# A change to a kernel

A Trainium2 kernel in raw Bass for eight cores. Each change is traced through the code before it is run; then its result is given, and at the end why.

## The inputs

From the reference program:

~~~python
kernel_name = 'mk_decoder_preln_d2_seqx_r8_15be74'
~~~

The reference program's inputs, by name, type and shape, before any split over the cores:

~~~text
x: float32 [4, 256, 256]
ctx_1024: float32 [4, 256, 128]
L0_attn_w_q: float32 [256, 256]
L0_attn_w_k: float32 [256, 256]
L0_attn_w_v: float32 [256, 256]
L0_attn_w_o: float32 [256, 256]
L0_xattn_in_proj_w: float32 [256, 128]
L0_xattn_conv_w: float32 [256, 1, 4]
L0_xattn_conv_b: float32 [256]
L0_xattn_x_proj_w: float32 [40, 256]
L0_xattn_dt_proj_w: float32 [256, 8]
L0_xattn_dt_proj_b: float32 [256]
L0_xattn_A_log: float32 [256, 16]
L0_xattn_D: float32 [256]
L0_ffn_c_fc: float32 [256, 1024]
L0_ffn_c_proj: float32 [256, 1024]
L1_attn_key: float32 [2, 256, 256]
L1_attn_value: float32 [2, 256, 256]
L1_attn_Wqkv: float32 [768, 256]
L1_attn_Wproj: float32 [256, 256]
L1_attn_bproj: float32 [256]
L1_xattn_Wq: float32 [256, 2048]
L1_xattn_Wk: float32 [128, 2048]
L1_xattn_Wv: float32 [128, 2048]
L1_xattn_Wo: float32 [2048, 256]
L1_xattn_gq: float32 [128]
L1_xattn_gk: float32 [128]
L1_ffn_wg: float32 [32, 256]
L1_ffn_w1: float32 [32, 256, 96]
L1_ffn_v1: float32 [32, 256, 96]
L1_ffn_w2: float32 [32, 96, 256]
~~~

## The kernel

This version passes the check below. Parts that the changes do not touch are left out, as marked.

~~~python
from contextlib import ExitStack
import concourse.bass as bass
from concourse import mybir
F32 = mybir.dt.float32
BF16 = mybir.dt.bfloat16
I32 = mybir.dt.int32
F32R = mybir.dt.float32r
ALU = mybir.AluOpType
ACT = mybir.ActivationFunctionType
AX = mybir.AxisListType
P = 128
B, S, D = 4, 256, 256
T = B * S // P
KD = D // P
TOK = B * S
CD = 128
H, HD = 16, 16
NS, DR, TAPS = 16, 8, 4
# ... lines 19 to 21 left out
NCORES = 8
OH = H // B
OW = OH * HD
WAC = 3 * OW
XH, XD = 16, 128
XW = XH * XD
E, EF, TOPK = 32, 96, 8
GE = 4
NG = E // GE
GW = GE * EF
GT = GW // P
EPS = 1e-5
SBANKS = (0, 1)
DECAY_BANKS = (6, 7)
C_BANK = 3
PAIRS = P // (2 * HD)
WO_BANKS = (4, 5, 0, 1)
GATED_BANKS = (0, 1, 4, 5)
XP_BANKS = (6, 4)
DT_BANKS = ((7, 6), (5, 4))
QK_BANKS = (0, 1, 2, 3, 0, 1, 2, 0)
V_BANKS = (0, 1, 1, 2)
CONTEXT_BANKS = ((6, 7), (2, 3))
KT_BANKS = (4, 5, 4, 5, 2, 3, 2, 3)
XN_BANKS = {2: (0, 1, 6, 7), 3: (0, 1, 2, 3)}
MAGIC = 1.5 * 2.0 ** 23
UNITS = ((0, 0), (0, 2), (0, 1), (0, 3), (1, 0), (1, 1), (1, 2), (1, 3))
ROOT_BITS = 0x5F1FFFF9
ROOT_STEP1, ROOT_PART = 2.38924456, 0.703952253
ROOT_STEP2 = (10 / (3 * ROOT_PART ** 2), 5 / ROOT_PART ** 4)
ROOT_FACTOR = ROOT_PART ** 5 * 3 / 8
NEG = -1e30
CPC = TAPS + 3 + NS
CREDIT = 4
PIECES = 4
FIRST = [0, 0]
for step in range(1, 2 * NS):
# ... lines 59 to 64 stand in the diff
    def __init__(self, eng, sem):
        self.eng, self.sem, self.n = eng, sem, 0
    def __call__(self, ins):
        ins.then_inc(self.sem, 1)
        self.n += 1
        self.eng.wait_ge(self.sem, self.n)
def decoder(nc, a, out, b_scratch):
    with ExitStack() as ctx:
        def sb(name, shape, dt=F32):
            return ctx.enter_context(nc.sbuf_tensor(name, shape, dt))
        def sem(name):
            return ctx.enter_context(nc.semaphore(name))
        bank = [ctx.enter_context(nc.psum_tensor(f"bank{i}", [P, 512], F32)) for i in range(8)]
        X = sb("X", [P, T, D])
        XN = sb("XN", [P, T, D])
        ATT = XN
        XNT = sb("XNT", [P, KD, TOK])
        XQ = XNT[:, 0, :].bitcast(BF16).rearrange("p (t e) -> p t e", t=T)
        XQT = XNT[:, 1, :].bitcast(BF16).rearrange("p (k n) -> p k n", k=KD)
        identf = sb("identf", [P, P])
        identb = sb("identb", [P, P], BF16)
        onesf = sb("onesf", [P, P])
        causal = sb("causal", [P, P], BF16)
        own_ = sb("own", [P, 8 + PAIRS])
        stats = sb("stats", [P, T, 6])
        mv = sb("mv", [P, T, 2])
        nv = sb("nv", [P, T])
        ny = sb("ny", [P, T])
        nt = sb("nt", [P, T])
        ni = sb("ni", [P, T], I32)
        mhalf = sb("mhalf", [P, T // 2])
        minus_magic = sb("minus_magic", [P, 1])
        QK = sb("QK", [P, 2, KD, TOK])
        QT, KT = QK[:, 0], QK[:, 1]
        ATTN = sb("ATTN", [P, 4224])
        V = ATTN[:, 0:2176].rearrange("p (t h d) -> p t h d", t=T, h=H)
        SBC = ATTN[:, 3200:4224]
        PR = sb("PR", [P, 2, 2, S])
        PT = sb("PT", [P, 2, 2, 2, P])
        mx = sb("mx", [P, 4, 2])
        rden = sb("rden", [P, 2, H])
        W0 = QT
        comb = sb("comb", [P, NS])
        absW = sb("absW", [P, 4 + 2 * PIECES])
        swi = sb("swi", [P, 6])
        sw = sb("sw", [P, 6])
        am = sb("am", [P, T])
        si = sb("si", [P, T])
        sx = sb("sx", [P, T])
        co = sb("co", [P, T])
        cq = sb("cq", [P, 4])
        CTXP = sb("CTXP", [P, B * CSEG])
        CTX = CTXP.rearrange("p (b l) -> p b l", b=B)
        CF = sb("CF", [P, KD, F])
        CPT = sb("CPT", [P, KF, D], BF16)
        pch_xpw = sb("pch_xpw", [P, KD, CPC + P])
        pch, xpw = pch_xpw[:, :, 0:CPC], pch_xpw[:, :, CPC:]
        WA = sb("WA", [P, KD, WAC])
        WP = sb("WP", [P, KD, D])
        bp = sb("bp", [1, D])
        g2 = sb("g2", [P, 1])
        gqk_wg = sb("gqk_wg", [P, 2 + KD * E])
        gqk, wg = gqk_wg[:, 0:2], gqk_wg[:, 2:].rearrange("p (k e) -> p k e", k=KD)
        UD = sb("UD", [P, 2, KD, TOK])
        U, DT = UD[:, 0], UD[:, 1]
        DTU = sb("DTU", [P, KD, TOK])
# ... lines 131 to 136 stand in the diff
        KV3 = sb("KV3", [2 * OW, TOK])
        QS = CPT[:].rearrange("p k n -> p (k n)").bitcast(F32)[:, 0:B * P].rearrange("p (b q) -> p b q", b=B)
        ATO = sb("ATO", [P, B * OH, HD])
        XO = sb("XO", [P, D])
        XNO = sb("XNO", [P, D])
        XT = sb("XT", [P, KD, P])
        rdo = sb("rdo", [P, B * OH])
        VV = ATTN[:, 0:2 * XW].rearrange("p (t n) -> p t n", t=2)
        WKV = QK[:].rearrange("p a k n -> p (a k n)").rearrange("p (w n) -> p w n", w=2)
        KTC = QK[:].rearrange("p a k n -> p (a k n)").rearrange("p (h s) -> p h s", h=XH)
        WO = UD[:].rearrange("p a k n -> p (a k n)").rearrange("p (h n) -> p h n", h=XH)
        QTC = sb("QTC", [P, XH, P])
        q_words = QTC[:].rearrange("p h q -> p (h q)")
        QO = X[:].rearrange("p t e -> p (t e)").rearrange("p (h b q) -> p h b q", h=OH, b=B)
        KRAW = [q_words, Y[:].rearrange("p k n -> p (k n)")]
        sqj = sb("sqj", [P, 2, 512])
        OT = sb("OT", [P, 2, 2, P])
        SG = QTC[:].rearrange("p h q -> p (h q)")[:, 0:2 * GW].rearrange("p (s n) -> p s n", s=2)
        HE = PR[:].rearrange("p a j s -> p (a j s)")[:, 0:2 * GW].rearrange("p (s n) -> p s n", s=2)
        HT3 = PT[:].rearrange("p a b c d -> p (a b c d)")[:, 0:2 * GW].rearrange("p (s n) -> p s n", s=2)
        ssk, rk = sb("ssk", [P, 2 * XH]), sb("rk", [P, 2 * XH])
        ssq, rs = sb("ssq", [P, XH]), sb("rs", [P, XH])
        nwt, nwi = sb("nwt", [P, 2 * XH]), sb("nwi", [P, 2 * XH], I32)
        nb, den, xrd = sb("nb", [P, 4, 2]), sb("den", [P, XH]), sb("xrd", [P, XH])
        GL, GS, GR = sb("GL", [P, E]), sb("GS", [P, E]), sb("GR", [P, E])
        gw, gm, top8 = sb("gw", [P, E]), sb("gm", [P, 2]), sb("top8", [P, TOPK])
        turn = ExitStack()
        def shared(name, shape, dt=F32):
            return turn.enter_context(nc.sbuf_tensor(name, shape, dt))
        SEL = shared("SEL", [P, NS, P], F32R)
        QTO = shared("QTO", [P, KD, TOK])
        CP = shared("CP", [P, KF, D])
        da_mem = shared("da_mem", [P, KD * TOK])
        scan_mem = shared("scan_mem", [P, KD * TOK])
        PROD = shared("PROD", [P, 2, 2 * KD, S])
        XRH = shared("XRH", [P, TOK], F32R)
        W0T = shared("W0T", [P, 4, KD, D], BF16)
# ... lines 174 to 176 left out
        W0f, T2f = (x.rearrange("p k n -> p (k n)") for x in (W0, PROD[:].rearrange("p a g l -> p (a g l)").rearrange(
# ... lines 178 to 180 left out
        BROWS = (q_words[:, TOK:TOK + 512], q_words[:, TOK + 512:2 * TOK], da_mem[:, 0:512], da_mem[:, 512:TOK])
# ... lines 182 to 193 left out
        T2 = PROD[:].rearrange("p a g l -> p (a g l)").rearrange("p (k n) -> p k n", k=KD)
# ... lines 195 to 207 left out
                     XN[:].rearrange("p t e -> p (t e)"), X[:].rearrange("p t e -> p (t e)")):
            WE.append(dead[:, 0:GWORDS])
        WE = [w.rearrange("p (w k n) -> p w k n", w=2, k=KD) for w in WE]
        W2 = [w.rearrange("p (i e) -> p i e", e=D) for w in (W2A[:], CF[:].rearrange("p k n -> p (k n)"), KRAW[1])]
        together = (("inw", "pch_xpw"), ("own", "dtw"), ("cf", "cp"), ("wa", "wp", "bp", "gqk_wg"), ("we5", "we6"), ("w2_1", "w2_2"))
        group = {n: g for g in together for n in g}
        first = {n: group.get(n, (n,))[0] for n in a}
        whole = {n: 16 * len(group.get(n, (n,))) for n in a}
        load_sems = {n: sem(f"load_{n}") for n in a if first[n] == n}
        load = {n: load_sems[first[n]] for n in a}
        consts = sem("consts")
        own_v, own_s, own_p = sem("own_v"), sem("own_s"), sem("own_p")
        block = ctx.enter_context(nc.Block())
        names = {}
        def ev(name):
            if name not in names:
                names[name] = sem(name)
            return names[name]
        RL = U.rearrange("p k n -> p (k n)").rearrange("p (s f) -> p s f", s=2)
        SQ = DT.rearrange("p k n -> p (k n)").rearrange("p (s f) -> p s f", s=2)
        QZ = DTU[:, 0, :].bitcast(BF16).rearrange("p (s f) -> p s f", s=2)
        HT = DTU[:, 1, :].bitcast(BF16).rearrange("p (s k n) -> p s k n", s=2, k=KF)
        @block.sync
        def _(sp):
            def get(name, dst):
                sp.dma_start(dst, a[name]).then_inc(load[name], 16)
            get("inw", inw[:])
            get("pch_xpw", pch_xpw[:])
            get("xa", X[:, 0:T // 2, :])
            get("ctxT", CTX[:, :, TAPS - 1:])
            get("w0", W0.rearrange("p k n -> p (k n)").rearrange("p (j k o) -> p j k o", j=4, k=KD))
            get("xb", X[:, T // 2:, :])
            get("own", own_[:])
            get("dtw", dtw[:])
            get("cf", CF[:])
            get("cp", CP[:])
            get("wa", WA[:])
            get("wp", WP[:])
            get("bp", bp[:])
            get("gqk_wg", gqk_wg[:])
            for c in range(2):
                half = slice(c * 512, c * 512 + 512)
                sp.wait_ge(ev("b_out"), c + 1)
                sp.dma_start(b_scratch[:, half], XRB[2 * NS:3 * NS, half]).then_inc(ev("b_saved"), 16)
                sp.wait_ge(ev("b_saved"), 16 * c + 16)
                for m in range(c * NS, c * NS + NS):
                    n = m % NS
                    if m == 2:
                        sp.wait_ge(ev("conv_mm"), 4)
                    if m >= len(BROWS):
                        sp.wait_ge(ev("dbu"), m - len(BROWS) + 1)
                    sp.dma_start(BROWS[m % len(BROWS)], b_scratch[n:n + 1, half].broadcast_to([P, 512])
                                 ).then_inc(ev("b_row%d" % (m % len(BROWS))), 16)
            parts = QK[:].rearrange("p a k (b n) -> p (a k) b n", b=B)
            for name, batches in (("wkv_a", slice(0, B - 1)), ("wkv_b", slice(B - 1, B))):
                sp.wait_ge(ev("s_mm0"), CREDIT + H * batches.stop)
                get(name, parts[:, :, batches, :])
            sp.wait_ge(ev("gated_t"), B)
            get("wq", WQ[:])
            sp.wait_ge(ev("qz"), T)
            get("wo", WO)
            sp.wait_ge(ev("pj_mm"), T)
            get("we4", WE[4])
            sp.wait_ge(ev("xn_t"), 8)
            get("we5", WE[5])
            get("we6", WE[6])
            sp.wait_ge(ev("kv_mm3"), 2)
            sp.wait_ge(ev("q_mm3"), 2)
            for g in range(4):
                get("we%d" % g, WE[g])
            get("w2_0", W2[0])
            sp.wait_ge(ev("s_mm3"), 8)
            get("we7", WE[7])
            sp.wait_ge(ev("kt_mm"), XH // 2)
            get("w2_1", W2[1])
            get("w2_2", W2[2])
            for name in load:
                sp.wait_ge(load[name], whole[name])
            sp.wait_ge(ev("own_path"), 5)
            sp.dma_start(out, XO[:]).then_inc(ev("stored"), 16)
            sp.wait_ge(ev("stored"), 16)
        @block.gpsimd
        def _(pool):
            own = Own(pool, own_p)
            pool.sem_inc(ev("y_acc"), CREDIT)
            def const(ins):
                ins.then_inc(consts, 1)
            own(pool.memset(identf[:], 0.0))
            own(pool.affine_select(out=identf[:], in_=identf[:], compare_op=ALU.not_equal, fill=1.0, base=0,
                                   pattern=[[-1, P]], channel_multiplier=1))
            own(pool.memset(onesf[:], 1.0))
            const(pool.tensor_copy(identb[:], identf[:]))
            own(pool.memset(causal[:], 0.0))
# ... lines 301 to 308 left out
                for j in range(TAPS):
                    ins = pool.tensor_scalar(TAPW[:, k, j, :], inw[:, k, :], pch[:, k, j:j + 1], 1.0, ALU.mult, ALU.mult)
                ins.then_inc(ev("tapw"), 1)
            own(pool.memset(mhalf[:], -0.5))
            own(pool.memset(minus_magic[:], -MAGIC))
            def root(n, y, v):
                pool.wait_ge(ev("var"), n)
                pool.tensor_tensor(y, v, mhalf[:, 0:v.shape[-1]], ALU.pow).then_inc(ev("root"), 1)
            lo, hi = slice(0, T // 2), slice(T // 2, T)
            root(1, ny[:, lo], nv[:, lo])
            pool.wait_ge(load["own"], whole["own"])
            own(pool.tensor_copy(DTWS[:], dtw[:]))
            for group in (1, 3):
                part = slice(2 * NS * group, 2 * NS * (group + 1))
                pool.tensor_tensor(DTWS[part, :], dtw[part, :], DTWS[part, :].bitcast(F32), ALU.subtract
                                   ).then_inc(ev("dtws"), 1)
                pool.wait_ge(ev("dtws"), 1 + group // 2)
            def scale_diagonal(c):
                ts = slice(c * T // 2, (c + 1) * T // 2)
                pool.wait_ge(ev("si"), c + 1)
                pool.tensor_tensor(DIAG[:, ts], identf[:].unsqueeze(1).broadcast_to([P, T // 2, P]),
                                   si[:, ts].unsqueeze(2).broadcast_to([P, T // 2, P]), ALU.mult).then_inc(ev("diag"), 1)
            scale_diagonal(0)
            root(2, ny[:, hi], nv[:, hi])
            def scale_w0(j):
                pool.tensor_scalar(T2f[:, j * KD * D:(j + 1) * KD * D], W0f[:, j * KD * D:(j + 1) * KD * D],
                                   sw[:, j:j + 1], MAGIC, ALU.mult, ALU.add).then_inc(ev("w0_scaled"), 1)
            pool.wait_ge(ev("scales"), 1)
            for j in range(4):
                scale_w0(j)
            scale_diagonal(1)
            def scan_inputs(m):
                half = state_half(m)[1]
                pool.wait_ge(ev("b_row%d" % (m % len(BROWS))), 16 * (m // len(BROWS) + 1))
                if m >= 2:
                    pool.wait_ge(ev("scan"), CREDIT + 2 * (m - 2) + KD)
                pool.tensor_tensor(DBU[m % 2], DTU[:, :, half],
# ... lines 346 to 357 stand in the diff
            for m in range(2 * NS):
                if m + 2 < 2 * NS:
                    scan_inputs(m + 2)
                if m == 6:
                    step, half = DT[:, :, 512:], slice(512, TOK)
                    pool.wait_ge(ev("a_neg"), 2)
                    pool.wait_ge(ev("dt_ln"), 2)
                    pool.tensor_tensor(step, step, TL[1], ALU.add).then_inc(ev("dt_sum"), 1)
                    pool.wait_ge(ev("dt_sum"), 2)
# ... lines 367 to 372 stand in the diff
            root(6, ny[:, hi], nv[:, hi])
            for i in range(T):
                pool.wait_ge(ev("sq_round"), i + 1)
                pool.tensor_scalar(co2[:, i:i + 1], rm[:, i:i + 1], 1.0 / 255.0, swi[:, 5:6], ALU.mult, ALU.mult)
                if i >= 2:
                    pool.wait_ge(ev("qz_t"), i - 1)
                pool.tensor_scalar(QZ[:, i % 2, :], SQ[:, i % 2, :], -MAGIC, 1.0, ALU.add, ALU.mult
                                   ).then_inc(ev("qz"), 1)
                pool.wait_ge(ev("norm_root"), 1)
                t, q = i // 4, i % 4
                keys = KRAW[t][:, q * 512:q * 512 + 512].rearrange("p (h d) -> p h d", h=4)
                norms = rk[:, t * XH + 4 * q:t * XH + 4 * q + 4].unsqueeze(2).broadcast_to([P, 4, XD])
                pool.tensor_tensor(keys, keys, norms, ALU.mult).then_inc(ev("kn"), 1)
                if i == 5:
                    pool.wait_ge(ev("w_hi"), 1)
                    pool.tensor_tensor(WA2[1][:], WA[:], WA2[0][:].bitcast(F32), ALU.subtract).then_inc(ev("w_lo"), 1)
            root(7, ny[:, lo], nv[:, lo])
            root(8, ny[:, hi], nv[:, hi])
            root(9, ny[:, 0:1], nv[:, 0:1])
            root(10, ny[:, 0:1], nv[:, 0:1])
        @block.scalar
        def _(act):
            for name in ("exp0", "pt0"):
                act.sem_inc(ev(name), CREDIT)
            act.preload_act_table(ACT.Silu)
            for k in range(KD):
                act.wait_ge(ev("tap_t"), k + 1)
                act.activation(TAPT[:, k].rearrange("p j n -> p (j n)"), bank[k][:], ACT.Copy).then_inc(ev("tapt"), 1)
            def conv_out(c, k):
                act.wait_ge(ev("conv_mm"), 2 * c + k + 1)
                act.activation(U[:, k, c * 512:c * 512 + 512], bank[4 + k][:], ACT.Silu,
                               bias=pch[:, k, TAPS:TAPS + 1]).then_inc(ev("u"), 1)
            def w0_magnitude(j):
                js = slice(j * KD * D, (j + 1) * KD * D)
                act.activation(absJ[0][:, js], W0f[:, js], ACT.Abs, accum_out=absW[:, j:j + 1]).then_inc(ev("abs_w"), 1)
            def x_rows(c):
                act.wait_ge(ev("xp_mm"), c + 1)
                act.activation(XRH[:, c * 512:c * 512 + 512], bank[XP_BANKS[c]][:], ACT.Copy).then_inc(ev("x_hi"), 1)
                act.activation(XRB[2 * NS:4 * NS, c * 512:c * 512 + 512], bank[XP_BANKS[c]][2 * NS:4 * NS, :], ACT.Copy
# ... lines 412 to 443 left out
            def skip_product(c):
                act.wait_ge(ev("sbc"), c + 1)
                for k in range(KD):
                    ins = act.activation(Y[:, k, c * 512:c * 512 + 512], U[:, k, c * 512:c * 512 + 512], ACT.Copy,
                                         scale=pch[:, k, TAPS + 1:TAPS + 2])
                ins.then_inc(ev("y_init"), 1)
# ... lines 450 to 479 left out
            def exponentials(b, u):
                g, nk = H * b + u, 1 + u % 2
                act.wait_ge(ev("mx0"), g + 1)
                act.wait_ge(ev("t_mm0"), CREDIT + g - 1)
# ... lines 484 to 488 left out
            def probs_out(b, u):
                g, nk = H * b + u, 1 + u % 2
                act.wait_ge(ev("t_mm0"), CREDIT + g + 1)
                act.wait_ge(ev("o_mm0"), CREDIT + g - 1)
                act.activation(PT[:, u % 2, :, 0:nk, :], bank[2][:].rearrange(
                    "p (j k q) -> p j k q", j=2, k=2)[:, :, 0:nk, :], ACT.Copy).then_inc(ev("pt0"), 1)
            def decay(m):
                n, half = state_half(m)
                if n == 0:
                    act.wait_ge(ev("dt_sum"), m // NS + 1)
                for k in range(KD):
                    act.wait_ge(ev("scan"), CREDIT + 2 * m + k - 1)
                    act.activation(DECAY[k][:].rearrange("p (b l) -> p b l", b=2)[:, :, 1:],
                                   DT[:, k, half].rearrange("p (b l) -> p b l", b=2)[:, :, 1:],
# ... lines 503 to 520 left out
            def key_rows(n):
# ... lines 522 to 524 left out
                if n >= PAIRS:
                    act.wait_ge(ev("s_mm0"), CREDIT + 2 * (n - PAIRS) + 2)
# ... lines 527 to 537 left out
            for m in range(1, 2 * NS):
# ... lines 539 to 542 left out
                    if g >= 1:
                        probs_out((g - 1) // H, (g - 1) % H)
                    if g % 2 == 0 and g // 2 + 2 < H // 2 * B:
                        key_rows(g // 2 + 2)
                    if g == FIRST[m] and m > 1:
                        decay(m)
                if m == 2:
                    exponential(1)
                elif m == 3:
                    act.preload_act_table(ACT.Ln)
                    logarithm(1)
                    act.preload_act_table(ACT.Exp)
                elif m == 4:
                    skip_product(1)
            probs_out(B - 1, H - 1)
            def context(u):
                t, q = UNITS[u]
                act.wait_ge(ev("cv_mm"), u + 1)
                act.activation(VV[:, t, q * 512:q * 512 + 512], bank[CONTEXT_BANKS[u % 2][1]][:], ACT.Copy)
                act.activation(KRAW[t][:, q * 512:q * 512 + 512], bank[CONTEXT_BANKS[u % 2][0]][:], ACT.Copy
                               ).then_inc(ev("ck_out"), 1)
                act.wait_ge(ev("ck_out"), u + 1)
                for j in range(4):
                    h = 4 * q + j
                    ins = act.activation(sqj[:, j % 2, j // 2 * XD:(j // 2 + 1) * XD], KRAW[t][:, h * XD:(h + 1) * XD],
                                         ACT.Square, accum_out=ssk[:, t * XH + h:t * XH + h + 1])
                ins.then_inc(ev("ssk"), 1)
                act.wait_ge(ev("ssk"), u + 1)
            act.preload_act_table(ACT.Silu)
            act.wait_ge(ev("o_mm0"), CREDIT + 16 * B)
            context(0)
            act.wait_ge(ev("scales"), 2)
            for raw, j in ((CP, 5), (CF, 4)):
                act.activation(raw[:], raw[:], ACT.Copy, scale=sw[:, j:j + 1], bias=MAGIC).then_inc(ev("ffn_scaled"), 1)
            act.wait_ge(ev("xq_t"), 3)
            act.activation(XQT[:, 0, :], bank[0][:].bitcast(BF16), ACT.Copy).then_inc(ev("xqt"), 1)
            context(1)
# ... lines 580 to 592 stand in the diff
                                   scale=ny[:, t:t + 1], bias=nt[:, t:t + 1]).then_inc(ev("sz"), 1)
            gates(0)
            ternary(1)
            gates(1)
            context(2)
            context(3)
            def high(L, half):
                for n in (2 * half, 2 * half + 1):
                    act.wait_ge(ev("xn_t"), 4 * (L - 2) + n + 1)
                    act.activation(XN2[0][:, n % 2, n // 2 * 512:n // 2 * 512 + 512], bank[XN_BANKS[L][n]][:], ACT.Copy
                                   ).then_inc(ev("xn_hi"), 1)
            act.wait_ge(ev("gated"), B)
            for u in range(4, 7):
                context(u)
            high(2, 0)
            context(7)
            for i in range(T + 2):
                if i == 3:
                    act.wait_ge(load["wa"], whole["wa"])
                    act.activation(WA2[0][:], WA[:], ACT.Copy).then_inc(ev("w_hi"), 1)
                if i < T:
                    act.wait_ge(ev("fc_mm"), i + 1)
                    if i >= 2:
                        act.wait_ge(ev("qz"), i - 1)
                    for c in range(2):
                        ins = act.activation(RL[:, i % 2, c * 512:c * 512 + 512], bank[2 * (i % 2) + c][:], ACT.Relu,
                                             scale=swi[:, 4:5])
                    ins.then_inc(ev("relu"), 1)
                    act.wait_ge(ev("relu"), i + 1)
                    act.activation(SQ[:, i % 2, :], RL[:, i % 2, :], ACT.Square).then_inc(ev("square"), 1)
                    if i == 0:
                        high(2, 1)
                if i >= 2:
                    t = i - 2
                    act.wait_ge(ev("qz_t"), t + 1)
                    if t >= 2:
                        act.wait_ge(ev("pj_mm"), t - 1)
# ... lines 630 to 720 left out
        def _(dve):
            own = Own(dve, own_v)
            def inverse_root(src, mul, add, out_scale, v, y, t, i):
                c = (ROOT_FACTOR * out_scale) ** -2
                own(dve.tensor_scalar(v, src, mul * c, add * c, ALU.mult, ALU.add))
                own(dve.tensor_scalar(i, v.bitcast(I32), 1, None, ALU.arith_shift_right))
                own(dve.tensor_scalar(y.bitcast(I32), i, -1.0, float(ROOT_BITS), ALU.mult, ALU.add))
                own(dve.tensor_tensor(t, y, y, ALU.mult))
                own(dve.scalar_tensor_tensor(t, t, -1.0, v, ALU.mult, ALU.mult))
                own(dve.scalar_tensor_tensor(y, t, ROOT_STEP1, y, ALU.add, ALU.mult))
                own(dve.tensor_tensor(t, y, y, ALU.mult))
                own(dve.scalar_tensor_tensor(t, t, -1.0, v, ALU.mult, ALU.mult))
                own(dve.scalar_tensor_tensor(t, t, ROOT_STEP2[0], t, ALU.add, ALU.mult))
                return dve.scalar_tensor_tensor(y, t, ROOT_STEP2[1], y, ALU.add, ALU.mult)
# ... lines 735 to 741 left out
            def variance(n, v, src):
                dve.tensor_scalar(v, src, EPS, None, ALU.add).then_inc(ev("var"), 1)
# ... lines 744 to 761 left out
            def scale_rows(src, tiles):
                for t in tiles:
                    dve.tensor_scalar(src[:, t, :], src[:, t, :], sx[:, t:t + 1], MAGIC, ALU.mult, ALU.add
# ... lines 765 to 773 left out
            for name in ("cm", "scan", "on0"):
                dve.sem_inc(ev(name), CREDIT)
            first, second = halves
            dve.wait_ge(consts, 1)
            own(dve.tensor_tensor(comb[:], identf[:, 0:NS], identf[:, 4 * NS:5 * NS], ALU.add))
            dve.tensor_copy(SEL[:], comb[:].unsqueeze(2).broadcast_to([P, NS, P])).then_inc(ev("sel"), 1)
# ... lines 780 to 789 left out
            dve.tensor_scalar(nv[:, T // 2:], mv[:, T // 2:, 1], EPS, None, ALU.add).then_inc(ev("var"), 1)
# ... lines 791 to 797 left out
            def x_low(c):
                cs = slice(c * 512, c * 512 + 512)
                dve.wait_ge(ev("x_hi"), c + 1)
                dve.tensor_tensor(XRH[4 * NS:, cs], bank[XP_BANKS[c]][4 * NS:, :], XRH[4 * NS:, cs].bitcast(F32), ALU.subtract
                                  ).then_inc(ev("x_lo"), 1)
            def positive_part():
                for k in range(KD):
                    dve.wait_ge(ev("dt_abs"), k + 1)
                    dve.tensor_scalar(DT[:, k, 0:512], bank[DT_BANKS[0][k]][:],
                                      pch[:, k, TAPS + 2:TAPS + 3], 0.0, ALU.add, ALU.max).then_inc(ev("dt_relu"), 1)
# ... lines 808 to 822 left out
            def residue(c):
                own_half = DT[:, :, c * 512:c * 512 + 512]
                dve.wait_ge(ev("dt_exp"), c + 1)
                own(dve.tensor_scalar(TM[c], TE[c], 1.0, 1.0, ALU.add, ALU.subtract))
                own(dve.tensor_tensor(TM[c], TE[c], TM[c], ALU.subtract))
                dve.wait_ge(ev("dt_relu"), KD * (c + 1))
                return dve.tensor_tensor(own_half, own_half, TM[c], ALU.add)
            x_low(0)
            row_scales(second)
            scale_rows(XN, second)
            positive_part()
            dve.wait_ge(load["own"], whole["own"])
            own(dve.tensor_scalar(cq[:, 0:1], swi[:, 0:1], float(HD) ** -0.5, None, ALU.mult))
            own(dve.tensor_scalar(cq[:, 2:4], own_[:, 6:8], cq[:, 0:1], None, ALU.mult))
            own(dve.tensor_scalar(co[:], si[:], swi[:, 2:3], None, ALU.mult))
            own(residue(0))
            dve.wait_ge(ev("dt_ln"), 1)
            dve.tensor_tensor(DT[:, :, 0:512], DT[:, :, 0:512], TL[0], ALU.add).then_inc(ev("dt_sum"), 1)
            dve.wait_ge(ev("a_exp"), 1)
            dve.tensor_scalar(A2[:], A2[:], -1.0, None, ALU.mult).then_inc(ev("a_neg"), 1)
            dve.wait_ge(ev("dt_sum"), 1)
            dve.tensor_tensor(DTU[:, :, 0:512], DT[:, :, 0:512], U[:, :, 0:512], ALU.mult).then_inc(ev("dt_ready"), 1)
            dve.wait_ge(ev("w0_scaled"), 4)
            for i in range(2):
                queries(i)
            round_rows(0, XN, second)
            for i in range(2, 4):
                keys(i)
            x_low(1)
            def maxima(b, u):
                nk = 1 + u % 2
                sbank = bank[SBANKS[u % len(SBANKS)]]
                dve.wait_ge(ev("s_mm0"), CREDIT + H * b + u + 1)
                dve.tensor_reduce(mx[:, u % 4, :], sbank[:].rearrange("p (j k) -> p j k", j=2)[:, :, 0:nk * P],
                                  AX.X, ALU.max, negate=True).then_inc(ev("mx0"), 1)
            def scan(m):
                dve.wait_ge(ev("dbu"), m + 1)
                dve.wait_ge(ev("cm"), CREDIT + m)
                for k in range(KD):
                    dve.wait_ge(ev("da"), 2 * m + k + 1)
                    dve.tensor_tensor_scan(ST[:, k], DECAY[k][:], DBU[m % 2][:, k], 0.0, ALU.mult, ALU.add
                                           ).then_inc(ev("scan"), 1)
# ... lines 865 to 871 stand in the diff
            def attention_out(b, qt):
                dve.wait_ge(ev("o_mm0"), CREDIT + H * b + H - 1 + qt)
                if b == 0:
                    dve.wait_ge(ev("dt_ready"), 2)
                o = bank[4 + qt][:, 0:H * (HD + 1)].rearrange("p (h d) -> p h d", h=H)
                own(dve.reciprocal(rden[:, qt], o[:, :, HD]))
                dve.tensor_tensor(ATT[:, 2 * b + qt, :].rearrange("p (h d) -> p h d", h=H), o[:, :, 0:HD],
                                  rden[:, qt].unsqueeze(2).broadcast_to([P, H, HD]), ALU.mult
                                  ).then_inc(ev("on0"), 1)
            def ahead(g):
                if g < H * B:
                    maxima(g // H, g % H)
            scan(0)
            dve.wait_ge(ev("w0t"), 4)
            read_out(0)
            for i in range(4, 6):
                queries(i)
            for i in range(6, 8):
                keys(i)
            for g in units(1):
                ahead(g)
            for m in range(1, 2 * NS):
                for g in units(m + 1)[:1]:
                    ahead(g)
                scan(m)
                done = [g // H - 1 for g in units(m) if g and g % H == 0]
                for b in done:
                    attention_out(b, 0)
                for g in units(m + 1)[1:]:
                    ahead(g)
                read_out(m)
                for b in done:
                    attention_out(b, 1)
                if m == 4:
                    residue(1).then_inc(ev("a_neg"), 1)
            dve.wait_ge(ev("mean_mm"), 2)
            own(dve.tensor_scalar(swi[:, 4:6], bank[6][:, 4:6], 1.0 / (D * F), EPS, ALU.mult, ALU.max))
            dve.reciprocal(sw[:, 4:6], swi[:, 4:6]).then_inc(ev("scales"), 1)
            attention_out(B - 1, 0)
            attention_out(B - 1, 1)
            dve.wait_ge(ev("on0"), CREDIT + 2 * B)
            row_maxima(ATT, range(T))
            row_scales(range(T))
            scale_rows(ATT, range(T))
            round_rows(T, ATT, range(T))
            own(dve.tensor_scalar(co[:], si[:], swi[:, 3:4], None, ALU.mult))
            xqt_high(4)
            def shift_rows(half, tiles):
                ts = slice(tiles[0], tiles[-1] + 1)
                dve.wait_ge(ev("root"), half + 3)
                dve.scalar_tensor_tensor(nt[:, ts], mv[:, ts, 0], -1.0, ny[:, ts], ALU.mult, ALU.mult
                                         ).then_inc(ev("ln1"), 1)
            for tiles in halves:
                for i in range(tiles[0] // 2, tiles[-1] // 2 + 1):
                    dve.wait_ge(ev("wo_mm"), i + 1)
                    for j in range(2):
                        t = 2 * i + j
                        ins = dve.scalar_tensor_tensor(X[:, t, :], bank[WO_BANKS[i]][:, j * D:(j + 1) * D],
                                                       co[:, t:t + 1], X[:, t, :], ALU.mult, ALU.add)
                own(ins)
                if tiles[0]:
                    shift_rows(0, halves[0])
                sums(tiles)
                ts = slice(tiles[0], tiles[-1] + 1)
                dve.tensor_scalar(nv[:, ts], mv[:, ts, 1], EPS, None, ALU.add).then_inc(ev("var"), 1)
                if tiles[0]:
# ... lines 938 to 944 stand in the diff
                                  ).then_inc(ev("gated"), 1)
            def add_gated(batches):
                for b in batches:
                    dve.wait_ge(ev("gated_t"), b + 1)
                    ins = dve.tensor_tensor(X[:, 2 * b:2 * b + 2, :], X[:, 2 * b:2 * b + 2, :],
                                            bank[GATED_BANKS[b]][:].rearrange("p (t e) -> p t e", t=2), ALU.add)
                own(ins)
            def low(L, half):
                for n in (2 * half, 2 * half + 1):
                    part = (slice(None), n % 2, slice(n // 2 * 512, n // 2 * 512 + 512))
                    dve.wait_ge(ev("xn_hi"), 4 * (L - 2) + n + 1)
                    dve.tensor_tensor(XN2[1][part], bank[XN_BANKS[L][n]][:], XN2[0][part].bitcast(F32), ALU.subtract
                                      ).then_inc(ev("xn_lo"), 1)
            add_gated(range(B // 2))
            sums(halves[0])
            dve.tensor_scalar(nv[:, 0:T // 2], mv[:, 0:T // 2, 1], EPS, None, ALU.add).then_inc(ev("var"), 1)
            add_gated(range(B // 2, B))
            dve.wait_ge(ev("root"), 5)
            normalise("ln", halves[0])
            sums(halves[1])
            deviations(6, halves[1])
            low(2, 0)
            normalise("ln", halves[1])
            def root(src, out_scale, n, dst):
                inverse_root(src, 1.0 / XD, EPS, out_scale, src, dst, nwt[:, 0:n], nwi[:, 0:n]
                             ).then_inc(ev("norm_root"), 1)
            dve.wait_ge(load["gqk_wg"], whole["gqk_wg"])
            dve.tensor_tensor(g2[:], gqk[:, 0:1], gqk[:, 1:2], ALU.mult).then_inc(ev("own_path"), 1)
            dve.wait_ge(ev("ssk"), 8)
            root(ssk[:], 1.0, 2 * XH, rk[:])
            for i in range(T + 3):
                if i < T:
                    dve.wait_ge(ev("relu"), i + 1)
                    own(dve.tensor_reduce(rm[:, i:i + 1], RL[:, i % 2, :], AX.X, ALU.max))
                    own(dve.tensor_scalar(rm[:, i:i + 1], rm[:, i:i + 1], rm[:, i:i + 1], EPS, ALU.mult, ALU.max))
                    own(dve.reciprocal(rx[:, i:i + 1], rm[:, i:i + 1]))
                    own(dve.tensor_scalar(rx[:, i:i + 1], rx[:, i:i + 1], 255.0, None, ALU.mult))
                    dve.wait_ge(ev("square"), i + 1)
                    dve.tensor_scalar(SQ[:, i % 2, :], SQ[:, i % 2, :], rx[:, i:i + 1], MAGIC, ALU.mult, ALU.add
# ... lines 984 to 986 left out
                if i >= 3:
# ... lines 988 to 991 left out
                    elif i == T + 1:
                        deviations(7, halves[0])
                    elif i == T + 2:
# ... lines 995 to 997 left out
                    dve.scalar_tensor_tensor(X[:, t, :], bank[6 + t % 2][:, 0:D], co2[:, t:t + 1], X[:, t, :],
                                             ALU.mult, ALU.add).then_inc(ev("ffn_out"), 1)
# ... lines 1000 to 1006 left out
            dve.scalar_tensor_tensor(XO[:], X[:, 1, :], own_[:, 1:2], XO[:], ALU.mult, ALU.add).then_inc(ev("own_path"), 1)
            dve.wait_ge(ev("own_path"), 2)
            low(3, 1)
            def own_queries(c):
# ... lines 1011 to 1014 left out
                own(dve.scalar_tensor_tensor(dst, q[:, :, 1, :], own_[:, 1:2], dst, ALU.mult, ALU.add))
# ... lines 1016 to 1033 left out
            dve.tensor_tensor(ATO[:], o[:, :, 0:HD], rdo[:].unsqueeze(2).broadcast_to([P, B * OH, HD]), ALU.mult
# ... lines 1035 to 1038 left out
            own(dve.tensor_tensor(XO[:], XO[:], bank[1][:, 0:D], ALU.add))
# ... lines 1040 to 1076 left out
            own(dve.tensor_tensor(XO[:], XO[:], bank[1][:, 0:D], ALU.add))
# ... lines 1078 to 1080 left out
            dve.tensor_scalar(GL[:], bank[1][:, 0:E], gm[:, 0:1], None, ALU.add).then_inc(ev("gate_sub"), 1)
            dve.wait_ge(ev("gate_exp"), 1)
            own(dve.tensor_reduce(gm[:, 0:1], GS[:], AX.X, ALU.add))
# ... lines 1084 to 1088 left out
            own(dve.tensor_reduce(gm[:, 1:2], GS[:], AX.X, ALU.add))
            own(dve.reciprocal(gm[:, 1:2], gm[:, 1:2]))
            own(dve.tensor_scalar(gw[:], GS[:], gm[:, 1:2], None, ALU.mult))
            for g in range(NG):
# ... lines 1093 to 1097 left out
                dve.tensor_tensor(he, he, gw[:, GE * g:GE * (g + 1)].unsqueeze(2).broadcast_to([P, GE, EF]), ALU.mult
                                  ).then_inc(ev("moe_h"), 1)
            dve.wait_ge(ev("moe_y_mm"), NG)
            dve.tensor_tensor(XO[:], XO[:], bank[0][:, 0:D], ALU.add).then_inc(ev("own_path"), 1)
        @block.tensor
        def _(pe):
# ... lines 1104 to 1109 left out
            for name in ("s_mm0", "t_mm0", "o_mm0"):
                pe.sem_inc(ev(name), CREDIT)
            pe.wait_ge(consts, 1)
            def keep_clock(n, b):
                for _ in range(n):
                    mm(bank[b][:], identb[:], identb[:].unsqueeze(1).broadcast_to([P, 4, P]))
# ... lines 1116 to 1125 left out
            def conv(c, k, taps):
# ... lines 1127 to 1129 left out
                if taps[-1] == TAPS - 1:
                    ins.then_inc(ev("conv_mm"), 1)
# ... lines 1132 to 1147 left out
            def x_proj(c):
                pe.wait_ge(ev("u"), 2 * c + 2)
                for k in range(KD):
                    ins = mm(bank[XP_BANKS[c]][:], xpw[:, k, :], U[:, k, c * 512:c * 512 + 512], k == 0, k == KD - 1)
# ... lines 1152 to 1206 left out
            def scores(b, u):
# ... lines 1208 to 1213 left out
                pe.wait_ge(ev("exp0"), CREDIT + H * b + u - len(SBANKS) + 1)
# ... lines 1215 to 1220 left out
            def transposes(b, u):
                nk = 1 + u % 2
                pe.wait_ge(ev("exp0"), CREDIT + H * b + u + 1)
                pe.wait_ge(ev("pt0"), CREDIT + H * b + u)
# ... lines 1225 to 1229 left out
            def values(b, u):
                hp, qt = u // 2, u % 2
                nk = 1 + qt
                pe.wait_ge(ev("pt0"), CREDIT + H * b + u + 1)
                if hp == 0:
                    pe.wait_ge(ev("on0"), CREDIT + 2 * b - 1 + qt)
# ... lines 1236 to 1241 left out
            def c_rows(m):
                pe.wait_ge(ev("cm"), CREDIT + m)
                n, half = state_half(m)
                mm(bank[C_BANK][:], SEL[:, n, :], XRH[:, half]).then_inc(ev("c_mm"), 1)
# ... lines 1246 to 1268 left out
            for m in range(1, 2 * NS):
# ... lines 1270 to 1278 left out
            pe.wait_ge(ev("scan"), CREDIT + 2 * KD * NS)
# ... lines 1280 to 1283 left out
            def context(u):
                t, q = UNITS[u]
                if u == 0:
                    pe.wait_ge(load["wkv_a"], whole["wkv_a"])
                    pe.wait_ge(ev("scales"), 2)
                    pe.wait_ge(ev("cm"), CREDIT + 32)
                elif u > 1:
# ... lines 1291 to 1298 left out
            pe.wait_ge(ev("pt0"), CREDIT + H * B)
# ... lines 1300 to 1321 left out
            def transpose_xn(L, half):
                for k in range(KD):
                    n = 2 * half + k
                    for t in range(4):
                        if k == 0:
                            pe.wait_ge(ev("ln"), T * (L - 2) + 4 * half + t + 1)
                        ins = pe.transpose(bank[XN_BANKS[L][n]][:, t * P:(t + 1) * P],
                                           XN[:, 4 * half + t, k * P:(k + 1) * P], identf[:])
# ... lines 1330 to 1577 left out
def kernel(**inputs):
# ... lines 1579 to 1588 left out
    dt_rows, b_rows, c_rows = xp[:, :DR], xp[:, DR:DR + NS], xp[:, DR + NS:]
# ... lines 1590 to 1592 left out
    dtw = np.zeros((4, 2 * NS, D), np.float32)
    dtw[:, NS:NS + DR] = v["L0_xattn_dt_proj_w"].T
# ... lines 1595 to 1621 left out
    for core in range(NCORES):
        batch, half = divmod(core, 2)
# ... lines 1624 to 1626 left out
        own[:, half] = 1
# ... lines 1628 to 1644 left out
    b_scratch = nc.dram_tensor("b_scratch", (NS, TOK), F32, kind="Internal").ap()
    decoder(nc, aps, out, b_scratch)
# ... lines 1647 to 1649 left out
~~~

## The check

Each version is built for the chip and then run in the instruction-level simulator with its race detector on. The run must end, and the outputs must be finite and agree with the reference within bounds. A version can fail by a data race, a semaphore race, a deadlock, NaN or inf, wrong values, a read of memory that it has not written, or a refusal by the build. The simulator fills memory that was never written with NaN and refuses most reads of bytes that still belong to an earlier tile.

## Change 1, to the kernel above

~~~diff
--- before.py
+++ after.py
@@ -59,6 +59,13 @@
     FIRST.append(FIRST[-1] + (3 if step in (20, 26) else 2))
 def units(m):
     return range(FIRST[m], FIRST[m + 1]) if m < 2 * NS else range(0)
+SIDE_STEPS = (tuple(range(3, NS, 2)), tuple(range(NS + 1, 2 * NS - 4, 2)))
+SIDE_ALL = SIDE_STEPS[0] + SIDE_STEPS[1]
+FOLD_STEPS = (NS + 2, 2 * NS - 3)
+def pool_sums(m):
+    return m - len([x for x in SIDE_ALL if x < m]) + (m > FOLD_STEPS[1])
+def side_sums(m):
+    return len([x for x in SIDE_ALL if x < m])
 def state_half(m):
     return m % NS, slice(m // NS * 512, m // NS * 512 + 512)
 class Own:
@@ -131,6 +138,7 @@
         Y = sb("Y", [P, KD, TOK])
         A2 = sb("A2", [P, KD, NS])
         XRB = CPT[:].rearrange("p k n -> p (k n)").bitcast(F32)
+        SIDE = (XRB.rearrange("p (k n) -> p k n", k=KD), U[:, :, 0:512])
         DIAG = Y[:, 0, :].rearrange("p (t n) -> p t n", t=T)
         rm, rx, co2 = sb("rm", [P, T]), sb("rx", [P, T]), sb("co2", [P, T])
         V3 = sb("V3", [P, T, OH, HD + 1])
@@ -346,12 +354,31 @@
                                    BROWS[m % len(BROWS)].unsqueeze(1).broadcast_to([P, KD, 512]), ALU.mult
                                    ).then_inc(ev("dbu"), 1)
             def sum_states(m):
+                c, half = m // NS, state_half(m)[1]
+                prod = PROD[:, m % 2].rearrange("p (k b) l -> p k (b l)", k=KD)
                 pool.wait_ge(ev("cm"), CREDIT + m + 1)
-                pool.wait_ge(ev("y_acc"), CREDIT + m)
-                pool.wait_ge(ev("y_init"), m // NS + 1)
-                ys = Y[:, :, state_half(m)[1]]
-                pool.tensor_tensor(ys, ys, PROD[:, m % 2].rearrange("p (k b) l -> p k (b l)", k=KD), ALU.add
-                                   ).then_inc(ev("y_acc"), 1)
+                if m == SIDE_STEPS[0][0]:
+                    pool.wait_ge(ev("b_saved"), 32)
+                    pool.dma_start(SIDE[0], prod).then_inc(ev("y_side"), 16)
+                elif m == SIDE_STEPS[1][0]:
+                    pool.wait_ge(ev("y_init"), 2)
+                    pool.wait_ge(ev("y_side"), 16 * side_sums(m))
+                    pool.dma_start(SIDE[1], prod).then_inc(ev("y_side"), 16)
+                elif m in SIDE_ALL:
+                    pool.wait_ge(ev("y_side"), 16 * side_sums(m))
+                    pool.dma_start(SIDE[c], prod, accum_op=ALU.add).then_inc(ev("y_side"), 16)
+                else:
+                    pool.wait_ge(ev("y_acc"), CREDIT + pool_sums(m))
+                    pool.wait_ge(ev("y_init"), c + 1)
+                    pool.tensor_tensor(Y[:, :, half], Y[:, :, half], prod, ALU.add).then_inc(ev("y_acc"), 1)
+            def fold_side(m):
+                if m == FOLD_STEPS[0]:
+                    pool.wait_ge(ev("y_side"), 16 * len(SIDE_STEPS[0]) + 16)
+                    pool.dma_start(Y[:, :, 0:512], SIDE[0], accum_op=ALU.add).then_inc(ev("y_fold"), 16)
+                elif m == FOLD_STEPS[1]:
+                    pool.wait_ge(ev("y_side"), 16 * len(SIDE_ALL))
+                    pool.wait_ge(ev("y_acc"), CREDIT + pool_sums(m) + 1)
+                    pool.tensor_tensor(Y[:, :, 512:], Y[:, :, 512:], SIDE[1], ALU.add).then_inc(ev("y_acc"), 1)
             pool.wait_ge(ev("dt_ready"), 1)
             scan_inputs(0)
             scan_inputs(1)
@@ -367,6 +394,7 @@
                     pool.tensor_tensor(DTU[:, :, half], step, U[:, :, half], ALU.mult).then_inc(ev("dt_ready"), 1)
                     pool.wait_ge(ev("dt_ready"), 2)
                 sum_states(m)
+                fold_side(m)
             root(3, ny[:, lo], nv[:, lo])
             root(4, ny[:, hi], nv[:, hi])
             root(5, ny[:, lo], nv[:, lo])
@@ -580,13 +608,15 @@
             def ternary(n):
                 raw, dst = ((CP, CPT), (CF, CFR))[n]
                 act.wait_ge(ev("ffn_scaled"), n + 1)
+                if n == 0:
+                    act.wait_ge(ev("y_fold"), 16)
                 if n == 1:
                     act.wait_ge(ev("ffn_w"), 1)
                 act.activation(dst[:], raw[:], ACT.Sign, bias=minus_magic[:]).then_inc(ev("ffn_w"), 1)
             ternary(0)
             def gates(half):
                 if half == 0:
-                    act.wait_ge(ev("y_acc"), CREDIT + 32)
+                    act.wait_ge(ev("y_acc"), CREDIT + pool_sums(2 * NS))
                 act.wait_ge(ev("ln1"), half + 1)
                 for t in range(half * T // 2, (half + 1) * T // 2):
                     act.activation(T2.rearrange("p k n -> p (k n)")[:, t * D:(t + 1) * D], X[:, t, :], ACT.Silu,
@@ -865,7 +895,10 @@
             def read_out(m):
                 dve.wait_ge(ev("c_mm"), m + 1)
                 dve.wait_ge(ev("scan"), CREDIT + 2 * m + KD)
-                dve.wait_ge(ev("y_acc"), CREDIT + m - 1)
+                if m - 2 in SIDE_ALL:
+                    dve.wait_ge(ev("y_side"), 16 * side_sums(m - 1))
+                else:
+                    dve.wait_ge(ev("y_acc"), CREDIT + pool_sums(max(m - 1, 0)))
                 dve.tensor_tensor(
                     PROD[:, m % 2].rearrange("p (k b) l -> p k (b l)", k=KD), ST,
                     bank[C_BANK][:].unsqueeze(1).broadcast_to([P, KD, 512]), ALU.mult).then_inc(ev("cm"), 1)
@@ -938,7 +971,8 @@
                     shift_rows(1, halves[1])
             zs = T2.rearrange("p k n -> p (k n)").rearrange("p (b k l) -> p b k l", b=B, k=KD)
             gt = T1.rearrange("p k n -> p (k n)").rearrange("p (b k l) -> p b k l", b=B, k=KD)
-            dve.wait_ge(ev("y_acc"), CREDIT + 32)
+            dve.wait_ge(ev("y_acc"), CREDIT + pool_sums(2 * NS))
+            dve.wait_ge(ev("y_fold"), 16)
             for b in range(B):
                 dve.wait_ge(ev("sz"), 2 * b + 2)
                 dve.tensor_tensor(gt[:, b], Y[:, :, b * S:(b + 1) * S], zs[:, b], ALU.mult
~~~

### Trace

**Step 1. The diff, hunk by hunk.**
- Module level: adds SIDE_STEPS, SIDE_ALL, FOLD_STEPS, pool_sums and side_sums.
- Buffers: adds SIDE, a pair of views. SIDE[0] is XRB (the bytes of CPT as fp32) and SIDE[1] is the first half of U.
- Pool `sum_states`: some steps become DMAs from PROD into SIDE on semaphore y_side, with a wait on b_saved at the first. `fold_side` is new and uses y_fold and y_acc.
- Pool loop: calls `fold_side(m)` after `sum_states(m)`.
- Scalar `ternary(0)` gains a wait on y_fold, and `gates(0)` gets a new y_acc threshold.
- Vector `read_out` takes y_side or y_acc according to m.
- Vector gating: new y_acc threshold and a wait on y_fold.

**Step 2. The step sets.** With NS = 16, SIDE_STEPS[0] = 3, 5, 7, 9, 11, 13, 15 (seven) and SIDE_STEPS[1] = 17, 19, 21, 23, 25, 27 (six). FOLD_STEPS = (18, 29). `pool_sums(32)` = 32 − 13 + 1 = 20. Pool performs 32 − 13 = 19 tensor adds plus the fold at 29, which is 20 y_acc increments. The two final thresholds of CREDIT + 20 are therefore reachable by count.

**Step 3. y_acc inside the loop.** At m = 2 the wait is CREDIT + 2, after sums 0 and 1. At m = 4 it is CREDIT + 3, after sums 0, 1, 2. At m = 29 it is CREDIT + 16; the sum makes 17, the fold waits for `pool_sums(29) + 1` = 17 and makes 18. At m = 30, `pool_sums(30)` = 30 − 13 + 1 = 18, and at m = 31 it is 19. The chain is consistent.

**Step 4. Shapes of the new views.** XRB is sliced with `c * 512:c * 512 + 512` for c = 1, so it has at least 1024 fp32 columns, and RL's split of U (2048 words) into two slots gives F = 1024 and KF = 8. CPT is then 8 × 256 bf16 = 1024 fp32 words, and SIDE[0] is [P, 2, 512]. The product view is [P, 2, 512] as well. Accumulating DMAs are issued from GpSimd, where the Trainium skill's DMA page places them. The operands look legal.

**Step 5. Reuse of PROD by `read_out`.** At m = 5, m − 2 = 3 is a side step, so the wait is y_side ≥ 16 × side_sums(4) = 16: the DMA of step 3. At m = 6 the wait is y_acc ≥ CREDIT + pool_sums(5) = CREDIT + 4, covering sums 0, 1, 2, 4. At m = 29, step 27 is a side step: side_sums(28) = 13, so 208. At m = 31, step 29's sum is the 17th, and pool_sums(30) = 18 covers it. Each PROD slot is released before it is rewritten, provided the waits are reached.

**Step 6. Can the first side step get past its wait on b_saved?** At m = 3 Pool executes `pool.wait_ge(ev("b_saved"), 32)`. The printed producer is the sync queue:

`for c in range(2):` → `wait_ge(ev("b_out"), c + 1)` → store to b_scratch with `then_inc(ev("b_saved"), 16)` → `wait_ge(ev("b_saved"), 16 * c + 16)` → `for m in range(c * NS, c * NS + NS):` the row broadcasts.

The second store, the only one that lifts b_saved from 16 to 32, stands after all sixteen row loads of c = 0. The question becomes what those loads need.

**Step 7. The row loads of c = 0 by hand.** BROWS has four entries, and `if m >= len(BROWS): sp.wait_ge(ev("dbu"), m - len(BROWS) + 1)`.
- m = 0 to 3: no dbu wait (m = 2 waits for conv_mm 4).
- m = 4: dbu ≥ 1. m = 9: dbu ≥ 6. m = 10: dbu ≥ 7. m = 15: dbu ≥ 12.

Thus b_saved = 32 requires dbu to have reached 12.

**Step 8. How many dbu increments precede Pool's wait.** dbu is incremented in `scan_inputs`. Pool calls `scan_inputs(0)` and `scan_inputs(1)` before the loop. In the loop, m = 0 calls it for 2, m = 1 for 3, m = 2 for 4 and m = 3 for 5, each before `sum_states(m)`. On arriving at `sum_states(3)`, dbu can reach at most 6. `scan_inputs(6)`, which would make 7, belongs to trip m = 4, behind the b_saved wait on the same Pool instruction stream.

**Step 9. Both sides of the cycle.** Sync halts at row m = 10 for dbu ≥ 7, with b_saved at 16. Pool halts in `sum_states(3)` for b_saved ≥ 32, with dbu at 6. Neither stream can skip a wait. Could another engine break this? The printed code has only the sync stores as sources of b_saved and only `scan_inputs` as the source of dbu; both sequences are printed in full around these lines. Timing does not matter: even instantaneous DMAs leave sync at row 10. The cycle was absent before, because `sum_states` depended only on cm, y_acc and y_init.

**Step 10. Is an earlier stop or race possible?** Trips 0 to 2 of `sum_states` use tensor adds with thresholds equal to the old ones (CREDIT + 0, 1, 2). `read_out` 0 to 4 wait for CREDIT + 0, 0, 1, 2, 3; the old values were CREDIT − 1, 0, 1, 2, 3. No new DMA is issued before the blocked wait, so no new write to XRB or U occurs. Vector can then run ahead only to `scan(5)`; `scan(6)` needs dbu ≥ 7. `read_out(5)` itself needs y_side ≥ 16 and never gets it, so Vector stops too, and the rest of the kernel starves behind it.

**Step 11. Remaining places.** For SIDE[1], the plain DMA at 17 waits y_init 2, after both skip products read U; Pool has already issued and waited for the second DTU product at m = 6. The first-half fold at 18 waits y_side ≥ 16 × 7 + 16 = 128, the DMA of step 17 included, which is exactly eight DMAs; the last add to that half, step 14, is behind the y_acc wait of step 18's sum. `ternary(0)` writes CPT only after y_fold ≥ 16. Other uses of XRB's bytes may lie in lines left out; they do not bear on the cycle.

**Step 12. Weighing.** The counts and the PROD release chain hold up on the printed lines. The b_saved wait at m = 3 does not: it needs sync to pass rows 10 to 15, which need dbu 7 to 12 from Pool instructions placed behind that wait. This is certain on every schedule and precedes every new memory access, so the forecast is a deadlock between Pool and sync.

Verdict before the run: it deadlocks (chance of passing: 2 in 100).

### Result

The version deadlocked.

~~~text
DeadlockException: Deadlock detected!
simulate(): machine quiescent with 9 timeline(s) still parked — deadlock:
  Core 0: PL waits for SP, SP waits for PL.
  Core 0: PL is stuck at I-276 (DMACopy, kernel.py:362): b_saved (Sem126) is 16 and must be >= 32. SP I-99 (DMACopy, kernel.py:259) would add 16, but comes 6 instructions after I-87, where SP is stuck.
  Core 0: SP is stuck at I-87 (DMACopy, kernel.py:267): dbu (Sem132) is 6 and must be >= 7. PL I-279 (TensorTensor, kernel.py:353) would add 1, but comes 2 instructions after I-276, where PL is stuck; 25 more instructions would add to it.
  Core 0: DVE is stuck at I-1917 (TensorTensor, kernel.py:902): y_side (Sem157) is 0 and must be >= 16. PL I-276 (DMACopy, kernel.py:362) would add 16, but PL is stuck at it; 12 more instructions would add to it.
  Core 0: PE is stuck at I-3223 (Matmult, kernel.py:1139): cm (Sem155) is 9 and must be >= 10. DVE I-1917 (TensorTensor, kernel.py:902) would add 1, but DVE is stuck at it; 26 more instructions would add to it.
  Core 0: ACT is stuck at I-756 (EventSemaphore, just before kernel.py:514): mx0 (Sem194) is 12 and must be >= 13. DVE I-1919 (TensorReduce, kernel.py:886) would add 1, but comes 1 instruction after I-1917, where DVE is stuck; 51 more instructions would add to it.
~~~

## Trying a fix

Steps 6 to 9 found this cycle: PL stands at b_saved 16 of 32, SP at dbu 6 of 7. The second store is to leave from behind rows 10 to 15. Placing it before row 4 keeps every side step and the wait that protects `XRB`.

~~~diff
--- before.py
+++ after.py
@@ -254,11 +254,16 @@
             get("bp", bp[:])
             get("gqk_wg", gqk_wg[:])
-            for c in range(2):
+            def save_rows(c):
                 half = slice(c * 512, c * 512 + 512)
                 sp.wait_ge(ev("b_out"), c + 1)
                 sp.dma_start(b_scratch[:, half], XRB[2 * NS:3 * NS, half]).then_inc(ev("b_saved"), 16)
                 sp.wait_ge(ev("b_saved"), 16 * c + 16)
+            save_rows(0)
+            for c in range(2):
+                half = slice(c * 512, c * 512 + 512)
                 for m in range(c * NS, c * NS + NS):
                     n = m % NS
+                    if m == len(BROWS):
+                        save_rows(1)
                     if m == 2:
                         sp.wait_ge(ev("conv_mm"), 4)
~~~

The second store now needs only b_out 2 and rows 0 to 3, none of which waits for dbu, so b_saved can reach 32 before Pool's step 3. The b_out increment is in a left-out line, likely on the copy into `XRB` that follows x_hi; `x_low(1)` waits for x_hi 2 before `scan(0)`, so no new cycle is expected. A hidden user of `XRB` or `U` bytes remains the chief risk. Chance of passing: 82 in 100.

The patched version passed the check.

The run confirms that the deadlock is gone and that the new order draws no race or wrong value under this check; the patched version was not run on a chip. The patch cures the fault. Rows 4 to 9 lose their freedom to go before the second store; that store could stand before row 10, its completion wait before row 16. The forecast's "needs only" also omits the first store's b_saved 16. Its b_out producer is a guess at a left-out line.

## Why change 1 failed

The deciding rule comes from the code's waits: a wait may not stand ahead, in its own engine's stream, of an instruction that its producer needs. Before the change `sum_states` waited only for cm, y_acc and y_init. Pool first needed the second store at `scan_inputs(16)`, whose row is loaded after it, and by then Pool has issued the dbu counts that rows 4 to 16 need. The Trainium skill's overview has each engine run its own instruction stream and synchronize only through semaphores, so a chip would hang too (not run).

The trace in hindsight. The trace's forecast was right, and steps 6 to 9 decided it. Step 10's stop of Vector at `read_out(5)` is confirmed by DVE at I-1917 with y_side 0. Step 4 inferred F = 1024 and KF = 8 from RL's split of U, as their definitions are left out. Step 11 left other uses of XRB's bytes open; the deadlock settles nothing there, though the patched version passed with the side buffers and folds unchanged. No second fault showed.

To carry over. When a change adds a wait to one engine's loop, list everything the producer must pass before that increment, and compare each count it needs with the number the waiting engine has issued before the new wait.
